# A change to a kernel

A Trainium2 kernel in raw Bass. Each change is traced through the code before it is run; then its result is given, and at the end why.

## The inputs

The reference program's inputs, by name, type and shape:

~~~text
x: float32 [4096, 128]
adj: float32 [4096, 4096]
L0_gnn_W: float32 [128, 128]
L0_gnn_b: float32 [128]
L1_gnn_W_msg: float32 [128, 128]
L1_gnn_b_msg: float32 [128]
L1_gnn_W_ih: float32 [384, 128]
L1_gnn_W_hh: float32 [384, 128]
L1_gnn_b_ih: float32 [384]
L1_gnn_b_hh: float32 [384]
L2_gnn_W_in: float32 [128, 128]
L2_gnn_W_out: float32 [128, 128]
L3_gnn_t: float32 [1]
L3_gnn_alpha: float32 [1]
L3_gnn_W: float32 [128, 128]
L3_gnn_b: float32 [128]
~~~

## The kernel

This version passes the check below. Parts that the changes do not touch are left out, as marked.

~~~python
import concourse.bass as bass
from concourse import mybir
from contextlib import ExitStack
N = 4096
F = 128
P = 128
GC = 1024
NG = N // GC
GB = GC // P
NB = N // P
JB = 2
VU = GC // (JB * P)
NU = NB // JB
BANK = 512
CH = GC // BANK
CB = BANK // P
RAW = 4
SPLIT = 3
EPS = 1e-5
L0, L1, L2, L2T, L3 = range(5)
LAYER = [0, 1, 2, 2, 3]
def visits():
# ... lines 23 to 42 left out
VISITS = visits()
# ... lines 44 to 46 left out
SWEEP = NG * NG
UNITS = len(VISITS) * VU
SAVED_AFTER = {(L1, 3, 2)}
PASS_ENDS = (SWEEP, SWEEP + 10, SWEEP + 21, len(VISITS) - 10, len(VISITS))
class Run:
    def __init__(self, p, g, first):
        self.p, self.g, self.first, self.last = p, g, first, first
    @property
    def closed(self):
        return (self.last + 1) * VU
def runs():
    out, open_run = [], {}
    for v, (g, j, products, _) in enumerate(VISITS):
        stage = sum(v >= end for end in PASS_ENDS)
        for p in products:
            if (p, g, stage) not in open_run:
                open_run[p, g, stage] = Run(p, g, v)
                out.append(open_run[p, g, stage])
            open_run[p, g, stage].last = v
            if (p, g, j) in SAVED_AFTER:
                del open_run[p, g, stage]
    for r in out:
        same = [s for s in out if (s.p, s.g) == (r.p, r.g)]
        r.final = r is same[-1]
        r.has_partial = r.final and len(same) > 1
    freed = [-1, -1]
    before = [None, None]
    for v in range(len(VISITS)):
        for r in [r for r in out if r.first == v]:
            r.bank = min((0, 1), key=lambda b: freed[b])
            assert freed[r.bank] < v
            r.before = before[r.bank]
            before[r.bank], freed[r.bank] = r, r.last
    return out
RUNS = runs()
TURN_AT, PROJECT_AT = 1, 1
MSG_AT, GATES_AT, MIX_AT = (1, 5), (3, 7), (7, 11)
TAKE_AT, HIGH_AT = 2, 6
ACT_MSG_AT, ACT_GATES_AT, ACT_NEW_AT, GRU_HIGH_AT = (4, 8), (7, 11), (8, 12), 15
OWN_AT, ADD_OWN_AT, RESIDUAL_AT, NORM_AT, LOW_AT = 1, 3, 4, 5, 7
DVE_NEW_AT, DVE_MIX_AT, DVE_GRU_AT, GRU_NORM_AT, GRU_LOW_AT = (7, 11), (8, 12), (10, 13), 14, 16
SPAN = {L0: 4, L1: 11, L2: 4, L2T: 4, L3: 4}
TAIL = 19
class Epilogue:
    def __init__(self, run, start):
        self.run, self.p, self.g, self.start = run, run.p, run.g, start
        run.epilogue = self
def epilogues():
    out, free = [], 0
    for r in sorted((r for r in RUNS if r.final), key=lambda r: (r.last, r.p)):
        out.append(Epilogue(r, max(r.closed, free)))
        free = out[-1].start + SPAN[r.p]
    return out
EPILOGUES = epilogues()
def before(e, products):
    return sum(x.p in products for x in EPILOGUES[:EPILOGUES.index(e)])
PROJ = (L0, L2, L2T, L3)
SELF = (L0, L1, L3)
NORM = (L0, L1, L2)
NORM_OF = {(0, g): g for g in range(NG)}
for _e in EPILOGUES:
    if _e.p in NORM:
        NORM_OF[LAYER[_e.p] + 1, _e.g] = NG + before(_e, NORM)
SPLIT_NO = {}
for _u in range(UNITS):
    if VISITS[_u // VU][2]:
        SPLIT_NO[_u] = len(SPLIT_NO)
def splits_before(unit):
    return sum(u < unit for u in SPLIT_NO)
def takes(on_vector):
    out = {}
    for r in sorted(RUNS, key=lambda r: (take_unit(r), r.last, not r.final, r.p)):
        if r.has_partial == on_vector:
            out[r] = len(out)
    return out
def take_unit(r):
    return (r.epilogue.start if r.final and r.p != L1 else r.closed) + TAKE_AT
ACT_TAKES, DVE_TAKES = takes(False), takes(True)
W0, WMSG, WIH, WHH, WIN, WOUT, W3 = 0, 1, 2, 5, 8, 9, 10
NPAR = 11
WEIGHT = {L0: W0, L2: WIN, L2T: WOUT, L3: W3}
BR0, BR3 = 0, 1
BMSG, BIH, BHH = 0, 1, 4
NCOL = 7
def build_gnn(nc, x_in, a_rows, a_cols, params, rows, alpha, out):
    F32, F32R = mybir.dt.float32, mybir.dt.float32r
    ACT = mybir.ActivationFunctionType
    ALU = mybir.AluOpType
    AX = mybir.AxisListType
    ctx = ExitStack()
    with ctx:
        def sb(name, shape, dt=F32):
            return ctx.enter_context(nc.sbuf_tensor(name, shape, dt))
        def sem(name):
            return ctx.enter_context(nc.semaphore(name))
# ... lines 142 to 146 left out
        h_low = [sb(f"h_low{i}", [P, NB, F], F32R) for i in range(2)]
        partial = [sb(f"partial{i}", [P, GC]) for i in range(NG)]
        par = sb("par", [P, NPAR * P + NCOL])
        cols = par[:, NPAR * P:]
        brow = sb("brow", [P, 2, F])
        alpha_col = sb("alpha_col", [P, 1])
        ybuf = sb("ybuf", [P, 2 * GC])
        y = ybuf[:, 0:GC]
        hsT = ybuf[:, GC:2 * GC]
        work = sb("work", [P, 2 * GC])
        tn = work[:, 0:GC]
        upd = work[:, GC:2 * GC]
        rrow = work[0:1, GC:2 * GC]
        msgT, gate_r = (y[:, i * BANK:(i + 1) * BANK] for i in range(2))
        gate_z, new_n = (upd[:, i * BANK:(i + 1) * BANK] for i in range(2))
        ident = sb("ident", [P, P])
        ones = sb("ones", [P, P])
        ones_r = sb("ones_r", [P, P], F32R)
        rsum = sb("rsum", [P, NB])
        csum = sb("csum", [P, NB])
        cpart = sb("cpart", [P, NG, NB])
        scale = {p: sb(f"scale{p}", [P, NB]) for p in PROJ}
        flag = sb("flag", [P, 2, NB])
        gbias = sb("gbias", [P, 2])
        one_m_a = sb("one_m_a", [P, 1])
        stats = sb("stats", [P, GB, 6])
        mv = sb("mv", [P, GB, 2])
        veps = sb("veps", [P, GB])
        rstd = sb("rstd", [P, GB])
        rscale = sb("rscale", [P, GB])
        mhalf = sb("mhalf", [P, GB])
        dplus = sb("dplus", [P, GB])
        dgrp = sb("dgrp", [P, GB])
        acc = ctx.enter_context(nc.psum_tensor("acc", [P, 2, GC], F32))
        E = ctx.enter_context(nc.psum_tensor("E", [P, 4, BANK], F32))
        def bank(i):
            return E[:, i, :]
        def banks(i):
            return E[:, i:i + 2, :].rearrange("p a b -> p (a b)")
        def w(i):
            return par[:, bass.ts(i, P)]
        def group(t, g):
            return t[:, g * GB:(g + 1) * GB, :]
        def blocks(flat):
            return flat.rearrange("p (b f) -> p b f", f=F)
        def partial_of(p, g):
            return partial[g - 2 if p == L2 else g]
# ... lines 194 to 210 left out
        small = sem("small")
        degrees_done = sem("degrees_done")
        stats_done = sem("stats_done")
        moments = sem("moments")
        var_ready = sem("var_ready")
        rstd_ready = sem("rstd_ready")
        rscale_ready = sem("rscale_ready")
        normed = sem("normed")
        high_ready = sem("high_ready")
        h_ready = sem("h_ready")
        bias_added = sem("bias_added")
        own_ready = sem("own_ready")
        self_turned = sem("self_turned")
        self_added = sem("self_added")
        selfT_ready = sem("selfT_ready")
        projected = sem("projected")
        biased = sem("biased")
        x_new = sem("x_new")
        msg_done = sem("msg_done")
        msg_ready = sem("msg_ready")
        gates_done = sem("gates_done")
        r_ready = sem("r_ready")
        z_ready = sem("z_ready")
        reset_done = sem("reset_done")
        new_sum = sem("new_sum")
        n_ready = sem("n_ready")
        mixing = sem("mixing")
        mixed = sem("mixed")
        mix_turned = sem("mix_turned")
        x_gru = sem("x_gru")
        stored = sem("stored")
        def wait(eng, semaphore, count):
            if count > 0:
                eng.wait_ge(semaphore, count)
        def sum_taken(eng, run):
            if run.has_partial:
                wait(eng, dve_take, DVE_TAKES[run] + 1)
            else:
                wait(eng, act_take, ACT_TAKES[run] + 1)
        def final_run(p, g):
            return next(r for r in RUNS if (r.p, r.g) == (p, g) and r.final)
        def partial_free(eng, r):
            if r.p == L1 and not r.has_partial and (r.g > 0 or r.final):
                if r.g > 0:
                    sum_taken(eng, final_run(L0, r.g))
            elif r.p == L2:
                wait(eng, msg_done, CH * (r.g - 2 + 1))
            elif r.p == L3 and r.g == 2:
                wait(eng, msg_done, CH * 3)
            elif r.p == L3:
                sum_taken(eng, final_run(L2, 3 if r.g == 1 else 2))
        def workspace_free(eng, e):
            wait(eng, rows_folded, NG)
            wait(eng, projected, before(e, PROJ))
            wait(eng, mix_turned, CH * before(e, (L1,)))
        block = ctx.enter_context(nc.Block())
        @block.sync
        def _(sp):
            for unit in range(UNITS):
                g, j, products, _ = VISITS[unit // VU]
                source = a_cols if products == [L2T] else a_rows
                wait(sp, dve_unit, unit - RAW + 1)
                sp.dma_start(raw[:, unit % RAW, :], source[g * NU + j * VU + unit % VU])\
                    .then_inc(landed[unit % RAW], 16)
                if unit == RAW:
                    sp.dma_start(x[:, :, :], x_in.rearrange("(b p) f -> p b f", p=P)).then_inc(x_loaded, 16)
                    sp.dma_start(par[:, :], params).then_inc(params_in, 16)
                    for r in range(2):
                        sp.dma_start(brow[:, r, :], rows[r:r + 1, :].partition_broadcast(P)).then_inc(rows_in, 16)
                    sp.dma_start(alpha_col[:, :], alpha.partition_broadcast(P)).then_inc(rows_in, 16)
            for e in EPILOGUES:
                if e.p == L3:
                    sp.wait_ge(x_new, before(e, PROJ) + 1)
                    sp.dma_start(out.rearrange("(b p) f -> p b f", p=P)[:, e.g * GB:(e.g + 1) * GB, :],
                                 group(x, e.g)).then_inc(stored, 16)
            sp.wait_ge(stored, 16 * NG)
        @block.gpsimd
        def _(pool):
            nc.gpsimd.memset(ones[:, :], 1.0).then_inc(consts, 1)
            nc.gpsimd.memset(mhalf[:, :], -0.5).then_inc(consts, 1)
            nc.gpsimd.memset(ident[:, :], 0.0).then_inc(consts, 1)
            pool.wait_ge(consts, 3)
            nc.gpsimd.affine_select(out=ident[:, :], in_=ident[:, :], compare_op=ALU.not_equal, fill=1.0,
                                    base=0, pattern=[[-1, P]], channel_multiplier=1).then_inc(consts, 1)
            def reciprocal_std(k):
                pool.wait_ge(var_ready, k + 1)
                nc.gpsimd.tensor_tensor(rstd[:, :], veps[:, :], mhalf[:, :], ALU.pow).then_inc(rstd_ready, 1)
            for g in range(NG):
                reciprocal_std(g)
                pool.wait_ge(rows_saved, g + 1)
                nc.gpsimd.tensor_tensor(dgrp[:, :], dplus[:, :], mhalf[:, :], ALU.pow).then_inc(d_ready, 1)
            with pool.Fori(NG, len(NORM_OF)) as k:
                reciprocal_std(k)
        @block.scalar
        def _(act):
            act.wait_ge(consts, 4)
            nc.scalar.copy(ones_r[:, :], ones[:, :]).then_inc(rounded, 1)
            def high_part(k, layer, g):
                act.wait_ge(normed, k + 1)
                nc.scalar.activation(group(h_high[layer % 2], g), blocks(tn), ACT.Relu).then_inc(high_ready, 1)
            def take(r):
                act.wait_ge(pe_unit, splits_before(r.closed))
                if r.final and r.p != L1:
                    workspace_free(act, r.epilogue)
                    target = hsT if r.p == L2 else y
                else:
                    partial_free(act, r)
                    target = partial_of(r.p, r.g)[:, :]
                if r.p == L3:
                    nc.scalar.activation(target, acc[:, r.bank, :], ACT.Copy, scale=alpha_col[:, 0:1])\
                        .then_inc(act_take, 1)
                else:
                    nc.scalar.copy(target, acc[:, r.bank, :]).then_inc(act_take, 1)
            def take_self(e):
                act.wait_ge(self_turned, before(e, SELF) + 1)
                workspace_free(act, e)
                nc.scalar.copy(hsT, banks(2)).then_inc(selfT_ready, 1)
            def message(e, q):
                act.wait_ge(msg_done, q + 1)
                wait(act, gates_done, q)
                wait(act, projected, before(e, PROJ))
                nc.scalar.activation(msgT, bank(1), ACT.Relu, bias=cols[:, BMSG:BMSG + 1]).then_inc(msg_ready, 1)
            def gates(q):
                act.wait_ge(gates_done, q + 1)
                nc.scalar.activation(gate_r, bank(2), ACT.Sigmoid, bias=gbias[:, 0:1]).then_inc(r_ready, 1)
                nc.scalar.activation(gate_z, bank(3), ACT.Sigmoid, bias=gbias[:, 1:2]).then_inc(z_ready, 1)
            def new_state(q):
                act.wait_ge(new_sum, q + 1)
                nc.scalar.activation(new_n, new_n, ACT.Tanh, bias=cols[:, BIH + 2:BIH + 3]).then_inc(n_ready, 1)
            def epilogue(e, at):
                if at == TAKE_AT and e.p == L1:
                    take_self(e)
                if e.p == L1:
                    for c in range(CH):
                        q = CH * before(e, (L1,)) + c
                        if at == ACT_MSG_AT[c]:
                            message(e, q)
                        if at == ACT_GATES_AT[c]:
                            gates(q)
                        if at == ACT_NEW_AT[c]:
                            new_state(q)
                if e.p in NORM and at == (GRU_HIGH_AT if e.p == L1 else HIGH_AT):
                    high_part(NG + before(e, NORM), LAYER[e.p] + 1, e.g)
            for unit in range(UNITS + TAIL):
                for e in EPILOGUES:
                    epilogue(e, unit - e.start)
                for r in ACT_TAKES:
                    if take_unit(r) == unit:
                        take(r)
                for g in range(NG):
                    if unit == (g + 1) * NU + ROW_HIGH_AT:
                        high_part(g, 0, g)
# ... lines 363 to 365 left out
                s = SPLIT_NO[unit]
                act.wait_ge(landed[unit % RAW], 16 * (unit // RAW + 1))
                wait(act, pe_unit, s - SPLIT + 1)
                if sums == "cols":
                    for jb in range(JB):
# ... lines 371 to 378 left out
        def _(dve):
            done = [0]
            def step(ins):
                done[0] += 1
                ins.then_inc(small, 1)
                dve.wait_ge(small, done[0])
            def statistics(k, g):
                wait(dve, h_ready, k)
                for b in range(GB):
                    last = nc.vector.bn_stats(stats[:, b, :], x[:, g * GB + b, :])
                last.then_inc(stats_done, 1)
                dve.wait_ge(stats_done, k + 1)
                for b in range(GB):
                    last = nc.vector.bn_aggr(mv[:, b, :], stats[:, b, :])
                last.then_inc(moments, 1)
                dve.wait_ge(moments, k + 1)
                nc.vector.tensor_scalar(veps[:, :], mv[:, :, 1], EPS, None, ALU.add).then_inc(var_ready, 1)
            def normalize(k, g):
                dve.wait_ge(rstd_ready, k + 1)
                factor = rstd
                if k < NG:
                    factor = rscale
                    dve.wait_ge(d_ready, g + 1)
                    nc.vector.tensor_tensor(rscale[:, :], rstd[:, :], dgrp[:, :], ALU.mult).then_inc(rscale_ready, 1)
                    dve.wait_ge(rscale_ready, k + 1)
                for b in range(GB):
                    last = nc.vector.tensor_scalar(tn[:, bass.ts(b, F)], x[:, g * GB + b, :], mv[:, b, 0:1],
                                                   factor[:, b:b + 1], ALU.subtract, ALU.mult)
                last.then_inc(normed, 1)
            def low_part(k, layer, g):
                dve.wait_ge(high_ready, k + 1)
                nc.vector.scalar_tensor_tensor(out=group(h_low[layer % 2], g), in0=blocks(tn), scalar=0.0,
                                               in1=group(h_high[layer % 2], g).bitcast(F32),
                                               op0=ALU.max, op1=ALU.subtract).then_inc(h_ready, 1)
            def own(e):
                layer = LAYER[e.p] % 2
                dve.wait_ge(h_ready, NORM_OF[LAYER[e.p], e.g] + 1)
                wait(dve, self_turned, before(e, SELF))
                wait(dve, mixed, CH * before(e, (L1,)))
                wait(dve, x_new, before(e, PROJ))
                nc.vector.tensor_tensor(blocks(upd), group(h_high[layer], e.g).bitcast(F32),
                                        group(h_low[layer], e.g).bitcast(F32), ALU.add).then_inc(own_ready, 1)
            def add_own(e):
                sum_taken(dve, e.run)
                dve.wait_ge(self_turned, before(e, SELF) + 1)
                if e.p == L3:
                    ins = nc.vector.scalar_tensor_tensor(out=y, in0=banks(2), scalar=one_m_a[:, 0:1], in1=y,
                                                         op0=ALU.mult, op1=ALU.add)
                else:
                    ins = nc.vector.tensor_tensor(y, y, banks(2), ALU.add)
                ins.then_inc(self_added, 1)
# ... lines 430 to 459 left out
            def guarded_reciprocal(deg, sc):
                step(nc.vector.tensor_scalar(flag[:, 0, :], deg[:, :], 0.0, None, ALU.is_gt))
                step(nc.vector.tensor_scalar(flag[:, 1, :], flag[:, 0, :], -1.0, 1.0, ALU.mult, ALU.add))
                step(nc.vector.tensor_tensor(flag[:, 0, :], flag[:, 0, :], deg[:, :], ALU.mult))
                step(nc.vector.tensor_tensor(flag[:, 0, :], flag[:, 0, :], flag[:, 1, :], ALU.add))
                nc.vector.reciprocal(sc[:, :], flag[:, 0, :]).then_inc(degrees_done, 1)
            def column_degrees():
                dve.wait_ge(act_unit, splits_before(COLUMNS_DONE))
                dve.wait_ge(degrees_done, 1)
                step(nc.vector.tensor_reduce(csum[:, :], cpart[:, :, :].rearrange("p g b -> p b g"), AX.X, ALU.add))
                guarded_reciprocal(csum, scale[L2T])
            def sweep_steps(g, at):
                if at == 0:
                    if g == 0:
# ... lines 474 to 476 left out
                if at == ROW_COPY_AT:
                    dve.wait_ge(rows_folded, g + 1)
                    wait(dve, row_done, g)
                    nc.vector.tensor_copy(rrow, E[0:1, 0:2, :].rearrange("p a b -> p (a b)")).then_inc(row_copied, 1)
                if at == ROW_SAVE_AT:
                    dve.wait_ge(row_spread, g + 1)
                    nc.vector.tensor_copy(rsum[:, bass.ts(g, GB)], bank(2)[:, 0:GB])
                    nc.vector.tensor_scalar(dplus[:, :], bank(2)[:, 0:GB], 1.0, None, ALU.add).then_inc(rows_saved, 1)
                if at == ROW_NORM_AT:
                    normalize(g, g)
                    nc.vector.tensor_copy(scale[L0][:, bass.ts(g, GB)], dgrp[:, :])
                if at == ROW_LOW_AT:
                    low_part(g, 0, g)
                    nc.vector.tensor_tensor(group(x, g), group(x, g),
                                            brow[:, BR0, :].unsqueeze(1).to_broadcast([P, GB, F]), ALU.add)\
                        .then_inc(bias_added, 1)
            def residual(e):
                v = before(e, PROJ)
                xg = group(x, e.g)
                dve.wait_ge(projected, v + 1)
                dve.wait_ge(degrees_done, 2 if e.p == L2T else 1)
                if e.p == L0:
                    dve.wait_ge(bias_added, e.g + 1)
                for b in range(GB):
                    other = brow[:, BR3, :] if e.p == L3 else xg[:, b, :]
                    last = nc.vector.scalar_tensor_tensor(
                        out=upd[:, bass.ts(b, F)] if e.p == L3 else xg[:, b, :],
                        in0=bank(b // CB)[:, bass.ts(b % CB, P)],
                        scalar=scale[e.p][:, e.g * GB + b:e.g * GB + b + 1], in1=other, op0=ALU.mult, op1=ALU.add)
                if e.p == L3:
                    last.then_inc(biased, 1)
                    dve.wait_ge(biased, before(e, (L3,)) + 1)
                    last = nc.vector.scalar_tensor_tensor(out=xg, in0=blocks(upd), scalar=0.0, in1=xg,
                                                          op0=ALU.max, op1=ALU.add)
                last.then_inc(x_new, 1)
                dve.wait_ge(x_new, v + 1)
            def new_state(q):
                dve.wait_ge(r_ready, q + 1)
                nc.vector.scalar_tensor_tensor(out=new_n, in0=bank(0), scalar=cols[:, BHH + 2:BHH + 3], in1=gate_r,
                                               op0=ALU.add, op1=ALU.mult).then_inc(reset_done, 1)
                dve.wait_ge(reset_done, q + 1)
                nc.vector.tensor_tensor(new_n, new_n, bank(1), ALU.add).then_inc(new_sum, 1)
            def mix(q, c):
                dve.wait_ge(n_ready, q + 1)
                nc.vector.tensor_tensor(gate_r, hsT[:, bass.ts(c, BANK)], new_n, ALU.subtract).then_inc(mixing, 1)
                dve.wait_ge(mixing, 2 * q + 1)
                nc.vector.tensor_tensor(gate_r, gate_r, gate_z, ALU.mult).then_inc(mixing, 1)
                dve.wait_ge(mixing, 2 * q + 2)
                nc.vector.tensor_tensor(gate_r, gate_r, new_n, ALU.add).then_inc(mixed, 1)
            def gru_residual(q, g, c):
                xc = x[:, g * GB + c * CB:g * GB + (c + 1) * CB, :]
                dve.wait_ge(mix_turned, q + 1)
                nc.vector.tensor_tensor(xc, xc, blocks(bank(2)), ALU.add).then_inc(x_gru, 1)
            def epilogue(e, at):
                if e.p in SELF and at == OWN_AT:
                    own(e)
                if e.p in (L0, L3) and at == ADD_OWN_AT:
                    add_own(e)
                if e.p in PROJ and at == RESIDUAL_AT:
                    residual(e)
                if e.p == L1:
                    for c in range(CH):
                        q = CH * before(e, (L1,)) + c
                        if at == DVE_NEW_AT[c]:
                            new_state(q)
                        if at == DVE_MIX_AT[c]:
                            mix(q, c)
                        if at == DVE_GRU_AT[c]:
                            gru_residual(q, e.g, c)
                if e.p in NORM:
                    k = NG + before(e, NORM)
                    if at == (DVE_GRU_AT[-1] if e.p == L1 else RESIDUAL_AT):
                        if e.p == L1:
                            dve.wait_ge(x_gru, CH * (before(e, (L1,)) + 1))
                        statistics(k, e.g)
                    if at == (GRU_NORM_AT if e.p == L1 else NORM_AT):
                        normalize(k, e.g)
                    if at == (GRU_LOW_AT if e.p == L1 else LOW_AT):
                        low_part(k, LAYER[e.p] + 1, e.g)
            for unit in range(UNITS + TAIL):
                for e in EPILOGUES:
                    epilogue(e, unit - e.start)
                for r in DVE_TAKES:
                    if take_unit(r) == unit:
                        take(r)
                for g in range(NG):
                    sweep_steps(g, unit - (g + 1) * NU)
                if unit == SWEEP * VU + 8:
# ... lines 565 to 572 left out
                if products:
                    s = SPLIT_NO[unit]
                    dve.wait_ge(act_unit, s + 1)
                    wait(dve, pe_unit, s - SPLIT + 1)
                    nc.vector.tensor_tensor(a_low[:, s % SPLIT, :], new, a_high[:, s % SPLIT, :].bitcast(F32),
                                            ALU.subtract).then_inc(dve_unit, 1)
                elif unit % NU == 0:
                    wait(dve, rows_folded, g)
                    nc.vector.tensor_copy(ybuf[:, :], new).then_inc(dve_unit, 1)
                else:
                    dve.wait_ge(dve_unit, unit)
                    nc.vector.tensor_tensor(ybuf[:, :], ybuf[:, :], new, ALU.add).then_inc(dve_unit, 1)
        @block.tensor
        def _(pe):
            pe.wait_ge(consts, 4)
            pe.wait_ge(rounded, 1)
            def fold_rows(g):
                pe.wait_ge(dve_unit, g * NU + (NG - g) * VU)
                wait(pe, row_copied, g)
                for c in range(CH):
                    for jb in range(JB):
                        last = nc.tensor.matmul(bank(c), ones[:, :], ybuf[:, jb * GC + c * BANK:jb * GC + (c + 1) * BANK],
                                                start=jb == 0, stop=g == 0 and jb == JB - 1)
                last.then_inc(rows_folded, 1)
            def spread_rows(g):
                pe.wait_ge(row_copied, g + 1)
                wait(pe, rows_saved, g)
                for b in range(GB):
                    last = nc.tensor.matmul(bank(2)[:, b:b + 1], rrow[:, bass.ts(b, P)], ones[0:1, 0:1],
                                            start=True, stop=True)
                last.then_inc(row_spread, 1)
            def turn_self(e):
                pe.wait_ge(rows_saved, NG)
                pe.wait_ge(own_ready, before(e, SELF) + 1)
                wait(pe, selfT_ready, before(e, (L1,)))
                wait(pe, self_added, before(e, (L0, L3)))
                wait(pe, z_ready, CH * before(e, (L1,)))
                wait(pe, x_gru, CH * before(e, (L1,)))
                for b in range(GB):
                    last = nc.tensor.transpose(bank(2 + b // CB)[:, bass.ts(b % CB, P)], upd[:, bass.ts(b, P)],
                                               ident[:, :])
                last.then_inc(self_turned, 1)
            def project(e):
                sum_taken(pe, e.run)
                wait(pe, x_new, before(e, PROJ))
                wait(pe, new_sum, CH * before(e, (L1,)))
                pe.wait_ge(row_copied, NG)
                if e.p in (L0, L3):
                    pe.wait_ge(self_added, before(e, (L0, L3)) + 1)
                source = hsT if e.p == L2 else y
                for b in range(GB):
                    last = nc.tensor.matmul(bank(b // CB)[:, bass.ts(b % CB, P)], source[:, bass.ts(b, P)],
                                            w(WEIGHT[e.p]), start=True, stop=True)
                last.then_inc(projected, 1)
            def message(e, q, c):
                sum_taken(pe, e.run)
                pe.wait_ge(x_new, before(e, PROJ))
                wait(pe, new_sum, q)
                nc.tensor.matmul(bank(1), w(WMSG), partial[e.g][:, bass.ts(c, BANK)], start=True, stop=True)\
                    .then_inc(msg_done, 1)
            def gates(e, q, c):
                m, h = msgT, hsT[:, bass.ts(c, BANK)]
                pe.wait_ge(selfT_ready, before(e, (L1,)) + 1)
                pe.wait_ge(msg_ready, q + 1)
                wait(pe, x_gru, q)
                for i in range(2):
                    nc.tensor.matmul(bank(2 + i), w(WIH + i), m, start=True, stop=False)
                    nc.tensor.matmul(bank(2 + i), w(WHH + i), h, start=False, stop=True)
                nc.tensor.matmul(bank(0), w(WHH + 2), h, start=True, stop=True)
                nc.tensor.matmul(bank(1), w(WIH + 2), m, start=True, stop=True).then_inc(gates_done, 1)
            def turn_mix(q):
                pe.wait_ge(mixed, q + 1)
                for b in range(CB):
                    last = nc.tensor.transpose(bank(2)[:, bass.ts(b, P)], gate_r[:, bass.ts(b, P)], ident[:, :])
                last.then_inc(mix_turned, 1)
            def epilogue(e, at):
                if e.p in SELF and at == TURN_AT:
                    turn_self(e)
                if e.p in PROJ and at == PROJECT_AT:
                    project(e)
                if e.p == L1:
                    for c in range(CH):
                        q = CH * before(e, (L1,)) + c
                        if at == MSG_AT[c]:
                            message(e, q, c)
                        if at == MIX_AT[c]:
                            turn_mix(q)
                        if at == GATES_AT[c]:
                            gates(e, q, c)
            def multiply(unit):
                v, k = unit // VU, unit % VU
                g, j, products, sums = VISITS[v]
                s = SPLIT_NO[unit]
                slot = s % SPLIT
                mine = [r for r in RUNS if r.p in products and r.g == g and r.first <= v <= r.last]
                pe.wait_ge(act_unit, s + 1)
                def column(jb, c):
                    return slice(jb * GC + c * BANK, jb * GC + (c + 1) * BANK)
                for r in mine:
                    if k == 0:
                        pe.wait_ge(h_ready, NORM_OF[LAYER[r.p], j] + 1)
                    if k == 0 and v == r.first and r.before is not None:
                        sum_taken(pe, r.before)
                    high, low = h_high[LAYER[r.p] % 2], h_low[LAYER[r.p] % 2]
                    for jb in range(JB):
                        b = j * GB + k * JB + jb
                        for part in (high, low):
                            for c in range(CH):
                                nc.tensor.matmul(acc[:, r.bank, bass.ts(c, BANK)], part[:, b, :],
                                                 a_high[:, slot, column(jb, c)],
                                                 start=v == r.first and k == 0 and jb == 0 and part is high,
                                                 stop=False)
                last_of_row = sums == "rows" and unit % NU == NU - 1
                if sums == "rows":
                    for jb in range(JB):
                        for c in range(CH):
                            nc.tensor.matmul(bank(c), ones_r[:, :], a_high[:, slot, column(jb, c)],
                                             start=False, stop=False)
                pe.wait_ge(dve_unit, unit + 1)
                if sums == "rows":
                    for jb in range(JB):
                        for c in range(CH):
                            last = nc.tensor.matmul(bank(c), ones_r[:, :], a_low[:, slot, column(jb, c)],
                                                    start=False, stop=last_of_row and jb == JB - 1)
                    if last_of_row:
                        last.then_inc(row_done, 1)
                for r in mine:
                    for jb in range(JB):
                        b = j * GB + k * JB + jb
                        for c in range(CH):
                            last = nc.tensor.matmul(acc[:, r.bank, bass.ts(c, BANK)],
                                                    h_high[LAYER[r.p] % 2][:, b, :], a_low[:, slot, column(jb, c)],
                                                    start=False, stop=v == r.last and k == VU - 1 and jb == JB - 1)
                last.then_inc(pe_unit, 1)
            for unit in range(UNITS + TAIL):
# ... lines 708 to 712 left out
                if unit == SWEEP * VU:
                    pe.wait_ge(params_in, 16)
                for e in EPILOGUES:
                    epilogue(e, unit - e.start)
                if unit in SPLIT_NO:
                    multiply(unit)
ROW_COPY_AT, ROW_SAVE_AT, ROW_NORM_AT, ROW_HIGH_AT, ROW_LOW_AT = 1, 2, 3, 3, 4
COLUMNS_DONE = VU * (1 + max(v for v, x in enumerate(VISITS) if x[3] == "cols"))
def kernel(**inputs):
# ... lines 722 to 724 left out
    def tiles(a):
        return np.ascontiguousarray(
            a.reshape(NU, JB, P, NG, GC).transpose(3, 0, 2, 1, 4).reshape(NG * NU, P, JB * GC))
# ... lines 728 to 739 left out
    aps = {k: nc.dram_tensor(k, v.shape, f32, kind="ExternalInput").ap() for k, v in arrays.items()}
    out = nc.dram_tensor("out", (N, F), f32, kind="ExternalOutput").ap()
# ... lines 742 to 745 left out
~~~

## The check

Each version is built for the chip and then run in the instruction-level simulator with its race detector on. The run must end, and the outputs must be finite and agree with the reference within bounds. A version can fail by a data race, a semaphore race, a deadlock, NaN or inf, wrong values, a read of memory that it has not written, or a refusal by the build. The simulator fills memory that was never written with NaN and refuses most reads of bytes that still belong to an earlier tile. The race detector takes semaphore waits and drains, with what follows from them, as order. Queue order serves between TensorE's matmuls and transposes, except in the row-tile case below; on another engine it does not order a compute instruction's write after an earlier compute instruction's read, whatever the distance. It also counts as data races, when nothing orders them, two engines on one PSUM bank and 32-partition quadrant, reads included; two matmuls from different row tiles of one tiling mode into one bank and quadrant; and two Pool instructions in which different Q7 cores both read or both write the same 16 partitions, the cores being counted from each operand's start partition. A wait on an engine's compute instruction covers its earlier compute instructions. Most reads of SBUF or PSUM bytes last written under another tensor's name are refused, padding included.

## Change 1, to the kernel above

~~~diff
--- before.py
+++ after.py
@@ -80,11 +80,11 @@
     return out
 RUNS = runs()
 TURN_AT, PROJECT_AT = 1, 1
-MSG_AT, GATES_AT, MIX_AT = (1, 5), (3, 7), (7, 11)
-TAKE_AT, HIGH_AT = 2, 6
-ACT_MSG_AT, ACT_GATES_AT, ACT_NEW_AT, GRU_HIGH_AT = (4, 8), (7, 11), (8, 12), 15
+MSG_AT, GATES_AT, MIX_AT = 1, (3, 6), 11
+TAKE_AT, SCALE_AT, HIGH_AT = 2, 3, 5
+ACT_MSG_AT, ACT_GATES_AT, ACT_NEW_AT, GRU_HIGH_AT = 3, (6, 9), (7, 10), 14
 OWN_AT, ADD_OWN_AT, RESIDUAL_AT, NORM_AT, LOW_AT = 1, 3, 4, 5, 7
-DVE_NEW_AT, DVE_MIX_AT, DVE_GRU_AT, GRU_NORM_AT, GRU_LOW_AT = (7, 11), (8, 12), (10, 13), 14, 16
+DVE_NEW_AT, DVE_MIX_AT, DVE_GRU_AT, GRU_NORM_AT, GRU_LOW_AT = (6, 9), (8, 11), 13, 14, 16
 SPAN = {L0: 4, L1: 11, L2: 4, L2T: 4, L3: 4}
 TAIL = 19
 class Epilogue:
@@ -98,10 +98,14 @@
         free = out[-1].start + SPAN[r.p]
     return out
 EPILOGUES = epilogues()
+def shifts_before(k):
+    return sum(NORM_OF[LAYER[e.p] + 1, e.g] < k for e in EPILOGUES if e.p in ACT_NORMED)
 def before(e, products):
     return sum(x.p in products for x in EPILOGUES[:EPILOGUES.index(e)])
 PROJ = (L0, L2, L2T, L3)
 SELF = (L0, L1, L3)
+ACT_SCALED = (L2, L2T, L3)
+ACT_NORMED = (L1, L2)
 NORM = (L0, L1, L2)
 NORM_OF = {(0, g): g for g in range(NG)}
 for _e in EPILOGUES:
@@ -157,7 +161,8 @@
         tn = work[:, 0:GC]
         upd = work[:, GC:2 * GC]
         rrow = work[0:1, GC:2 * GC]
-        msgT, gate_r = (y[:, i * BANK:(i + 1) * BANK] for i in range(2))
+        msgT = y
+        gate_r = sb("gate_r", [P, BANK])[:, :]
         gate_z, new_n = (upd[:, i * BANK:(i + 1) * BANK] for i in range(2))
         ident = sb("ident", [P, P])
         ones = sb("ones", [P, P])
@@ -174,6 +179,7 @@
         veps = sb("veps", [P, GB])
         rstd = sb("rstd", [P, GB])
         rscale = sb("rscale", [P, GB])
+        shift = sb("shift", [P, GB])
         mhalf = sb("mhalf", [P, GB])
         dplus = sb("dplus", [P, GB])
         dgrp = sb("dgrp", [P, GB])
@@ -215,6 +221,7 @@
         var_ready = sem("var_ready")
         rstd_ready = sem("rstd_ready")
         rscale_ready = sem("rscale_ready")
+        shift_ready = sem("shift_ready")
         normed = sem("normed")
         high_ready = sem("high_ready")
         h_ready = sem("h_ready")
@@ -224,6 +231,7 @@
         self_added = sem("self_added")
         selfT_ready = sem("selfT_ready")
         projected = sem("projected")
+        scaled = sem("scaled")
         biased = sem("biased")
         x_new = sem("x_new")
         msg_done = sem("msg_done")
@@ -254,15 +262,15 @@
                 if r.g > 0:
                     sum_taken(eng, final_run(L0, r.g))
             elif r.p == L2:
-                wait(eng, msg_done, CH * (r.g - 2 + 1))
+                wait(eng, msg_done, r.g - 2 + 1)
             elif r.p == L3 and r.g == 2:
-                wait(eng, msg_done, CH * 3)
+                wait(eng, msg_done, 3)
             elif r.p == L3:
                 sum_taken(eng, final_run(L2, 3 if r.g == 1 else 2))
         def workspace_free(eng, e):
             wait(eng, rows_folded, NG)
             wait(eng, projected, before(e, PROJ))
-            wait(eng, mix_turned, CH * before(e, (L1,)))
+            wait(eng, mix_turned, before(e, (L1,)))
         block = ctx.enter_context(nc.Block())
         @block.sync
         def _(sp):
@@ -305,6 +313,13 @@
         def _(act):
             act.wait_ge(consts, 4)
             nc.scalar.copy(ones_r[:, :], ones[:, :]).then_inc(rounded, 1)
+            def normalize(k, g):
+                act.wait_ge(shift_ready, shifts_before(k) + 1)
+                wait(act, h_ready, k)
+                for b in range(GB):
+                    last = nc.scalar.activation(tn[:, bass.ts(b, F)], x[:, g * GB + b, :], ACT.Relu,
+                                                scale=rstd[:, b:b + 1], bias=shift[:, b:b + 1])
+                last.then_inc(normed, 1)
             def high_part(k, layer, g):
                 act.wait_ge(normed, k + 1)
                 nc.scalar.activation(group(h_high[layer % 2], g), blocks(tn), ACT.Relu).then_inc(high_ready, 1)
@@ -325,11 +340,18 @@
                 act.wait_ge(self_turned, before(e, SELF) + 1)
                 workspace_free(act, e)
                 nc.scalar.copy(hsT, banks(2)).then_inc(selfT_ready, 1)
-            def message(e, q):
-                act.wait_ge(msg_done, q + 1)
-                wait(act, gates_done, q)
+            def scale_projection(e):
+                act.wait_ge(projected, before(e, PROJ) + 1)
+                wait(act, x_new, before(e, PROJ))
+                act.wait_ge(degrees_done, 2 if e.p == L2T else 1)
+                for b in range(GB):
+                    last = nc.scalar.activation(upd[:, bass.ts(b, F)], bank(b // CB)[:, bass.ts(b % CB, P)], ACT.Copy,
+                                                scale=scale[e.p][:, e.g * GB + b:e.g * GB + b + 1])
+                last.then_inc(scaled, 1)
+            def message(e):
+                act.wait_ge(msg_done, before(e, (L1,)) + 1)
                 wait(act, projected, before(e, PROJ))
-                nc.scalar.activation(msgT, bank(1), ACT.Relu, bias=cols[:, BMSG:BMSG + 1]).then_inc(msg_ready, 1)
+                nc.scalar.activation(msgT, banks(0), ACT.Relu, bias=cols[:, BMSG:BMSG + 1]).then_inc(msg_ready, 1)
             def gates(q):
                 act.wait_ge(gates_done, q + 1)
                 nc.scalar.activation(gate_r, bank(2), ACT.Sigmoid, bias=gbias[:, 0:1]).then_inc(r_ready, 1)
@@ -340,16 +362,20 @@
             def epilogue(e, at):
                 if at == TAKE_AT and e.p == L1:
                     take_self(e)
+                if e.p in ACT_SCALED and at == SCALE_AT:
+                    scale_projection(e)
                 if e.p == L1:
+                    if at == ACT_MSG_AT:
+                        message(e)
                     for c in range(CH):
                         q = CH * before(e, (L1,)) + c
-                        if at == ACT_MSG_AT[c]:
-                            message(e, q)
                         if at == ACT_GATES_AT[c]:
                             gates(q)
                         if at == ACT_NEW_AT[c]:
                             new_state(q)
                 if e.p in NORM and at == (GRU_HIGH_AT if e.p == L1 else HIGH_AT):
+                    if e.p in ACT_NORMED:
+                        normalize(NG + before(e, NORM), e.g)
                     high_part(NG + before(e, NORM), LAYER[e.p] + 1, e.g)
             for unit in range(UNITS + TAIL):
                 for e in EPILOGUES:
@@ -405,6 +431,10 @@
                     last = nc.vector.tensor_scalar(tn[:, bass.ts(b, F)], x[:, g * GB + b, :], mv[:, b, 0:1],
                                                    factor[:, b:b + 1], ALU.subtract, ALU.mult)
                 last.then_inc(normed, 1)
+            def mean_shift(k):
+                dve.wait_ge(rstd_ready, k + 1)
+                nc.vector.scalar_tensor_tensor(out=shift[:, :], in0=mv[:, :, 0], scalar=-1.0, in1=rstd[:, :],
+                                               op0=ALU.mult, op1=ALU.mult).then_inc(shift_ready, 1)
             def low_part(k, layer, g):
                 dve.wait_ge(high_ready, k + 1)
                 nc.vector.scalar_tensor_tensor(out=group(h_low[layer % 2], g), in0=blocks(tn), scalar=0.0,
@@ -493,21 +523,27 @@
             def residual(e):
                 v = before(e, PROJ)
                 xg = group(x, e.g)
-                dve.wait_ge(projected, v + 1)
-                dve.wait_ge(degrees_done, 2 if e.p == L2T else 1)
+                if e.p in ACT_SCALED:
+                    dve.wait_ge(scaled, before(e, ACT_SCALED) + 1)
+                else:
+                    dve.wait_ge(projected, v + 1)
+                    dve.wait_ge(degrees_done, 1)
                 if e.p == L0:
                     dve.wait_ge(bias_added, e.g + 1)
-                for b in range(GB):
-                    other = brow[:, BR3, :] if e.p == L3 else xg[:, b, :]
-                    last = nc.vector.scalar_tensor_tensor(
-                        out=upd[:, bass.ts(b, F)] if e.p == L3 else xg[:, b, :],
-                        in0=bank(b // CB)[:, bass.ts(b % CB, P)],
-                        scalar=scale[e.p][:, e.g * GB + b:e.g * GB + b + 1], in1=other, op0=ALU.mult, op1=ALU.add)
-                if e.p == L3:
-                    last.then_inc(biased, 1)
+                    for b in range(GB):
+                        last = nc.vector.scalar_tensor_tensor(
+                            out=xg[:, b, :], in0=bank(b // CB)[:, bass.ts(b % CB, P)],
+                            scalar=scale[L0][:, e.g * GB + b:e.g * GB + b + 1], in1=xg[:, b, :],
+                            op0=ALU.mult, op1=ALU.add)
+                elif e.p == L3:
+                    nc.vector.tensor_tensor(blocks(upd), blocks(upd),
+                                            brow[:, BR3, :].unsqueeze(1).to_broadcast([P, GB, F]), ALU.add)\
+                        .then_inc(biased, 1)
                     dve.wait_ge(biased, before(e, (L3,)) + 1)
                     last = nc.vector.scalar_tensor_tensor(out=xg, in0=blocks(upd), scalar=0.0, in1=xg,
                                                           op0=ALU.max, op1=ALU.add)
+                else:
+                    last = nc.vector.tensor_tensor(xg, xg, blocks(upd), ALU.add)
                 last.then_inc(x_new, 1)
                 dve.wait_ge(x_new, v + 1)
             def new_state(q):
@@ -522,11 +558,10 @@
                 dve.wait_ge(mixing, 2 * q + 1)
                 nc.vector.tensor_tensor(gate_r, gate_r, gate_z, ALU.mult).then_inc(mixing, 1)
                 dve.wait_ge(mixing, 2 * q + 2)
-                nc.vector.tensor_tensor(gate_r, gate_r, new_n, ALU.add).then_inc(mixed, 1)
-            def gru_residual(q, g, c):
-                xc = x[:, g * GB + c * CB:g * GB + (c + 1) * CB, :]
-                dve.wait_ge(mix_turned, q + 1)
-                nc.vector.tensor_tensor(xc, xc, blocks(bank(2)), ALU.add).then_inc(x_gru, 1)
+                nc.vector.tensor_tensor(hsT[:, bass.ts(c, BANK)], gate_r, new_n, ALU.add).then_inc(mixed, 1)
+            def gru_residual(e):
+                dve.wait_ge(mix_turned, before(e, (L1,)) + 1)
+                nc.vector.tensor_tensor(group(x, e.g), group(x, e.g), blocks(banks(2)), ALU.add).then_inc(x_gru, 1)
             def epilogue(e, at):
                 if e.p in SELF and at == OWN_AT:
                     own(e)
@@ -541,16 +576,19 @@
                             new_state(q)
                         if at == DVE_MIX_AT[c]:
                             mix(q, c)
-                        if at == DVE_GRU_AT[c]:
-                            gru_residual(q, e.g, c)
+                    if at == DVE_GRU_AT:
+                        gru_residual(e)
                 if e.p in NORM:
                     k = NG + before(e, NORM)
-                    if at == (DVE_GRU_AT[-1] if e.p == L1 else RESIDUAL_AT):
+                    if at == (DVE_GRU_AT if e.p == L1 else RESIDUAL_AT):
                         if e.p == L1:
-                            dve.wait_ge(x_gru, CH * (before(e, (L1,)) + 1))
+                            dve.wait_ge(x_gru, before(e, (L1,)) + 1)
                         statistics(k, e.g)
                     if at == (GRU_NORM_AT if e.p == L1 else NORM_AT):
-                        normalize(k, e.g)
+                        if e.p in ACT_NORMED:
+                            mean_shift(k)
+                        else:
+                            normalize(k, e.g)
                     if at == (GRU_LOW_AT if e.p == L1 else LOW_AT):
                         low_part(k, LAYER[e.p] + 1, e.g)
             for unit in range(UNITS + TAIL):
@@ -607,7 +645,7 @@
                 wait(pe, selfT_ready, before(e, (L1,)))
                 wait(pe, self_added, before(e, (L0, L3)))
                 wait(pe, z_ready, CH * before(e, (L1,)))
-                wait(pe, x_gru, CH * before(e, (L1,)))
+                wait(pe, x_gru, before(e, (L1,)))
                 for b in range(GB):
                     last = nc.tensor.transpose(bank(2 + b // CB)[:, bass.ts(b % CB, P)], upd[:, bass.ts(b, P)],
                                                ident[:, :])
@@ -624,26 +662,30 @@
                     last = nc.tensor.matmul(bank(b // CB)[:, bass.ts(b % CB, P)], source[:, bass.ts(b, P)],
                                             w(WEIGHT[e.p]), start=True, stop=True)
                 last.then_inc(projected, 1)
-            def message(e, q, c):
+            def message(e):
                 sum_taken(pe, e.run)
                 pe.wait_ge(x_new, before(e, PROJ))
-                wait(pe, new_sum, q)
-                nc.tensor.matmul(bank(1), w(WMSG), partial[e.g][:, bass.ts(c, BANK)], start=True, stop=True)\
-                    .then_inc(msg_done, 1)
+                wait(pe, new_sum, CH * before(e, (L1,)))
+                for c in range(CH):
+                    last = nc.tensor.matmul(bank(c), w(WMSG), partial[e.g][:, bass.ts(c, BANK)], start=True, stop=True)
+                last.then_inc(msg_done, 1)
             def gates(e, q, c):
-                m, h = msgT, hsT[:, bass.ts(c, BANK)]
+                m, h = msgT[:, bass.ts(c, BANK)], hsT[:, bass.ts(c, BANK)]
                 pe.wait_ge(selfT_ready, before(e, (L1,)) + 1)
-                pe.wait_ge(msg_ready, q + 1)
-                wait(pe, x_gru, q)
+                pe.wait_ge(msg_ready, before(e, (L1,)) + 1)
+                if c > 0:
+                    pe.wait_ge(z_ready, q)
+                    pe.wait_ge(new_sum, q)
                 for i in range(2):
                     nc.tensor.matmul(bank(2 + i), w(WIH + i), m, start=True, stop=False)
                     nc.tensor.matmul(bank(2 + i), w(WHH + i), h, start=False, stop=True)
                 nc.tensor.matmul(bank(0), w(WHH + 2), h, start=True, stop=True)
                 nc.tensor.matmul(bank(1), w(WIH + 2), m, start=True, stop=True).then_inc(gates_done, 1)
-            def turn_mix(q):
-                pe.wait_ge(mixed, q + 1)
-                for b in range(CB):
-                    last = nc.tensor.transpose(bank(2)[:, bass.ts(b, P)], gate_r[:, bass.ts(b, P)], ident[:, :])
+            def turn_mix(e):
+                pe.wait_ge(mixed, CH * (before(e, (L1,)) + 1))
+                for b in range(GB):
+                    last = nc.tensor.transpose(bank(2 + b // CB)[:, bass.ts(b % CB, P)], hsT[:, bass.ts(b, P)],
+                                               ident[:, :])
                 last.then_inc(mix_turned, 1)
             def epilogue(e, at):
                 if e.p in SELF and at == TURN_AT:
@@ -651,14 +693,13 @@
                 if e.p in PROJ and at == PROJECT_AT:
                     project(e)
                 if e.p == L1:
+                    if at == MSG_AT:
+                        message(e)
                     for c in range(CH):
-                        q = CH * before(e, (L1,)) + c
-                        if at == MSG_AT[c]:
-                            message(e, q, c)
-                        if at == MIX_AT[c]:
-                            turn_mix(q)
                         if at == GATES_AT[c]:
-                            gates(e, q, c)
+                            gates(e, CH * before(e, (L1,)) + c, c)
+                    if at == MIX_AT:
+                        turn_mix(e)
             def multiply(unit):
                 v, k = unit // VU, unit % VU
                 g, j, products, sums = VISITS[v]
~~~

### Trace

1. Hunks in order.
- Constants: message becomes one step (PE 1, ACT 3); `GATES_AT` (3, 6); `MIX_AT` 11; ACT gates (6, 9), new state (7, 10); DVE new state (6, 9), mix (8, 11), GRU 13; `SCALE_AT` 3, `HIGH_AT` 5, `GRU_HIGH_AT` 14.
- `shifts_before`, `ACT_SCALED`, `ACT_NORMED` added.
- Buffers: `msgT = y` at full width, a separate `gate_r` [P, 512], `shift` [P, GB]; semaphores `shift_ready`, `scaled`.
- `msg_done` and `mix_turned` now count once per L1 epilogue.
- ACT gains `normalize` (writes `tn`), `scale_projection` (reads E banks 0-1, writes `upd`), and a whole-group `message`.
- DVE gains `mean_shift`; `residual` uses `scaled`; mix writes `hsT`; `gru_residual` is whole-group on banks 2-3.
- PE: `message`, `turn_mix` whole-group; `gates` drops `x_gru` and, for c > 0, waits on `z_ready` and `new_sum`.

2. Counts. PE `message(e)` increments `msg_done` once; ACT waits `before(e, (L1,)) + 1`, so 1, 2, 3, 4. `partial_free` asks for `r.g - 2 + 1`, i.e. 1 and 2, or 3. `turn_mix` increments `mix_turned` once; DVE waits 1 to 4 and `workspace_free` matches. `x_gru` is waited at the same scale in `turn_self` and before `statistics`. `mixed` stays at 2 per epilogue and `turn_mix` waits `CH * (... + 1)`. These agree.

3. Could the new schedule hang? At unit start+6 PE `gates(c=1)` waits `z_ready` 1 and `new_sum` 1 (first epilogue). ACT at +6 runs `gates(0)`, needing `gates_done` 1 from PE +3; DVE at +6 runs `new_state(0)`, needing `r_ready` 1. ACT's split of +5 needs `pe_unit` only up to the split of +3 (less three, plus one), which PE issued already, so this proceeds. At +9 to +11 the chain is ACT gates(1), DVE new_state(1), ACT tanh at +10, DVE mix(1) at +11, PE `turn_mix` at +11. The following epilogue's `turn_self` at +12 waits for `x_gru` from DVE +13, and DVE's split of +12 needs PE only through +10. No cycle appears.

4. `scale_projection`: is `upd` free when ACT overwrites it? It waits `projected, before + 1`. PE `project` came after `sum_taken` of this run, whose ACT take passed `workspace_free` with `mix_turned`, so earlier mixes are finished reading `gate_z` and `new_n`. For L3, `turn_self` read `upd` earlier and `project` waits `self_added`. Banks 0-1 are rewritten only by a later `project` waiting `x_new`, or a message waiting `x_new`, which follows `scaled`. ACT reading PSUM with a [P,1] scale is the form already used in `take`. The Trainium skill's PSUM page allows ScalarE to read it. This one holds.

5. ACT `normalize`: `shift_ready` increments once per L1 or L2 norm, and `shifts_before(k) + 1` counts the L1/L2 norms before k. `mean_shift` waits `rstd_ready, k + 1`. Later overwrites of `rstd` by Pool need `var_ready` from `statistics(k+1)`, which waits `h_ready` k+1, hence `high_ready`, hence `normed`. `mv` and `shift` are protected by the same `wait(dve, h_ready, k)`. ReLU applied twice leaves the same values. `rstd * x - mean * rstd` is the right affine. Closed.

6. `msgT`: ACT writes all of `y` from `banks(0)` after `msg_done`; PE issued message after `new_sum` for all earlier chunks, which implies earlier gate matmuls read the old `msgT`. PE `gates(0)` overwrites banks 0-1 only after `msg_ready`. `gates(1)` overwrites banks 2-3 after `z_ready` (whose wait also covers the earlier `gate_r` instruction) and banks 0-1 after `new_sum`. PSUM is ordered.

7. `gate_r`, `gate_z` and `new_n` are single buffers used by both chunks. In the version before, chunk 1's gates waited `wait(pe, x_gru, q)`, which followed `mix_turned`, then `mixed`, so chunk 0's mix was finished. What replaces that order? First L1 epilogue, q = 0 then 1:
- DVE mix(0) at +8 waits `n_ready` 1, then writes `gate_r`, multiplies `gate_r` by `gate_z`, and last reads `gate_r` and `new_n` into `hsT`, incrementing `mixed` to 1.
- ACT gates(1) at +9 waits only `act.wait_ge(gates_done, q + 1)`, i.e. 2, then writes `gate_r` and `gate_z`.
- `gates_done` 2 comes from PE `gates` c=1, which waited `selfT_ready`, `msg_ready`, `z_ready` 1, `new_sum` 1.
`new_sum` 1 comes from DVE new_state(0) at +6, two units ahead of mix(0). Nothing in this chain follows `mixed`.

8. Could the unit pipeline supply the order? Before its +9 epilogue ACT did the split of +8, which waits `pe_unit, s - SPLIT + 1`: PE through the split of +5. PE `multiply` of +5 waited `dve_unit` of +5, before DVE reached mix(0). `landed` of +8 rests on `dve_unit` through +4 (`unit - RAW + 1`). ACT's own new_state(0) at +7 waits `new_sum` 1, again older. Takes ask `splits_before(r.closed)`, at units two or more behind, or older epilogues. So ACT may write `gate_r` for chunk 1 while DVE is still using chunk 0's.

9. The same gap on DVE: new_state(1) at +9 writes `new_n` after mix(0)'s final read of it. It waits `r_ready` 2, which descends from step 7's chain, and never waits `mixed`. Queue order on that engine does not order a write after an earlier read under the check. The waits on `mixing` stop at the second of mix(0)'s three instructions, so the last read of `new_n` stays uncovered.

10. Is `mixed` waited anywhere in time? `own` waits it for later SELF epilogues and `turn_mix` at +11 waits 2; both come after the +9 writes. Chunk 1 to the next epilogue's chunk 0 is ordered by `turn_self` on `x_gru`, so the hole is only between the two chunks, once in each L1 epilogue.

11. `hsT` in mix: written after the `mixing` waits, and PE gates(0) read that half before `gates_done` 1, so it closes. Added SBUF is 2 KiB plus small columns; the total cannot be formed from the printed lines. The bodies left out bear on none of the chunk waits.

12. Weighing: no refusal or hang was found ahead of it. The expected first failure is a data race on `gate_r` and `gate_z` (ACT gates(1) against DVE mix(0)), with `new_n` on DVE as a second instance. Actual timing may well keep values right, but the detector works from waits, and no wait links `mixed` 1 to those writes.

Verdict before the run: it fails with a data race (chance of passing: 5 in 100).

### Result

The version failed with a data race.

~~~text
RaceCondition: Single-core race (core 0)
WRITE(gate_r) without proper synchronization with prior op READ(gate_r) which is DVE instruction #419, but this WRITE is only synchronized with DVE instructions through #414.
Prior Instruction I-2826 : DVE TensorTensor wait:S[mixing]>=2 out=[dt.float32@ybuf_set+1024:[[2048, 128], [1, 512]]] in=[dt.float32@gate_r_set:[[512, 128], [1, 512]], dt.float32@work_set+1536:[[2048, 128], [1, 512]]] op=AluOpType.add  update:S[mixed]++1
Current Instruction I-1054 : ACT Activation wait:S[gates_done]>=2 out=[dt.float32@gate_r_set:[[512, 128], [1, 512]]] in=[dt.float32@E_set+1024:[[2048, 128], [1, 512]], dt.float32@gbias_set:[[2, 128], [1, 1]], 1, 0] func=ActivationFunctionType.Sigmoid  update:S[r_ready]++1
~~~

## Trying a fix

Step 7 found it: ACT I-1054 is the chunk 1 sigmoid in `gates`, waiting only on `gates_done` 2, and DVE I-2826 is the last read of `gate_r` in `mix`. Waiting on `mixed` before both sigmoids also cures `gate_z` and, through `r_ready`, step 9's `new_n`.

~~~diff
--- before.py
+++ after.py
@@ -355,4 +355,5 @@
             def gates(q):
                 act.wait_ge(gates_done, q + 1)
+                wait(act, mixed, q)
                 nc.scalar.activation(gate_r, bank(2), ACT.Sigmoid, bias=gbias[:, 0:1]).then_inc(r_ready, 1)
                 nc.scalar.activation(gate_z, bank(3), ACT.Sigmoid, bias=gbias[:, 1:2]).then_inc(z_ready, 1)
~~~

Chunk 1's sigmoids now follow `mixed` 1, and the DVE write of `new_n` follows `r_ready` 2, so all three buffers close. ACT at +9 waits for DVE at +8, whose `n_ready` comes from ACT at +7, so no cycle is expected. The count `q` matches one `mixed` per chunk. The remaining risk is a fault that the first one hid, in the new ACT `normalize` or `scale_projection` or in left-out lines; the printed waits there appear complete. Chance of passing: 87 in 100.

The patched version passed the check.

The run confirms that no race, hang or wrong value is left under the check; it was not run on a chip. The patch cures the fault for `gate_r`, `gate_z` and `new_n`. It gives up the overlap of chunk 1's sigmoids with chunk 0's `mix`. A wait on `mixed` in PE `gates` for c > 0 would serve too, but would hold back chunk 1's matmuls as well.

## Why change 1 failed

The rule is the check's: semaphore waits or drains, with what follows from them, must order a write after an earlier read of the same bytes. That holds between engines, as for `gate_r`, and within one engine other than TensorE, as for `new_n` on DVE.

Before the change, PE's `wait(pe, x_gru, q)` supplied it. `x_gru` followed `mix_turned`, which followed `mixed`, so chunk 1's `gates_done` implied that chunk 0's mix was over.

The Trainium skill's architecture page calls unsynchronised concurrent access to the same memory a real hazard, so a chip could overwrite `gate_r` under the read.

The trace in hindsight. Step 7 decided it, and step 8 shut out the unit pipeline.

Step 3 is false in two counts: "only up to the split of +3" is +2, and "needs PE only through +10" is +9, since `s - SPLIT + 1` is a count of s - 2. Step 4 is false in "rewritten only by a later `project`" or a message: `gates` writes `bank(0)` and `bank(1)` too, after the message. Its "whose ACT take" is wrong where a run has a partial: `sum_taken` then waits on DVE's `take`, whose body is left out. Step 5 is loose in one count: `shifts_before(k)` counts the L1/L2 norms before k, and the `+ 1` is norm k itself.

The message names `gate_r` only. The printed lines leave `gate_z`, and step 9's `new_n`, open by the same gap, though no run reported either.

To carry over. When a wait is dropped or replaced by an earlier one, check every buffer, in SBUF as in PSUM, whose reuse the old wait also ordered. Here that means following `gates_done` back to the last reader of `gate_r`, `gate_z` and `new_n`.
